# A change to a kernel

A Trainium2 kernel in raw Bass for eight cores. Each change is traced through the code before it is run; then its result is given, and at the end why.

## The inputs

From the reference program:

~~~python
kernel_name = 'mk_prb_d1_jaxref_1024_2b498a'
def setup_inputs(seed: int = 0):
    np.random.seed(seed)
    _w = jnp.asarray
    def _L0_attn_setup():
        import jax, jax.numpy as jnp
        import numpy as np
        B, S, D_IN, D_OUT = (4, 2048, 1024, 1024)
        key = jax.random.key(seed)
        ks = jax.random.split(key, 7)
        return {'X': jax.random.normal(ks[0], (B, S, D_IN), dtype=jnp.float32), 'Wq': jax.random.normal(ks[1], (D_IN, D_OUT), dtype=jnp.float32) * (1.0 / np.sqrt(D_IN)), 'bq': jax.random.normal(ks[2], (D_OUT,), dtype=jnp.float32) * 0.02, 'Wk': jax.random.normal(ks[3], (D_IN, D_OUT), dtype=jnp.float32) * (1.0 / np.sqrt(D_IN)), 'bk': jax.random.normal(ks[4], (D_OUT,), dtype=jnp.float32) * 0.02, 'Wv': jax.random.normal(ks[5], (D_IN, D_OUT), dtype=jnp.float32) * (1.0 / np.sqrt(D_IN)), 'bv': jax.random.normal(ks[6], (D_OUT,), dtype=jnp.float32) * 0.02}
    _L0_attn_in = _L0_attn_setup()
    def _L0_ffn_setup():
        import jax, jax.numpy as jnp
        import numpy as np
        EMB = 1024
        FF = 4 * EMB
        def _ternary(w):
            scale = jnp.maximum(jnp.mean(jnp.abs(w)), 1e-08)
            w_t = jnp.clip(jnp.round(w / scale), -1.0, 1.0)
            return w + jax.lax.stop_gradient(w_t - w)
        key = jax.random.key(seed)
        kx, k1, k2, kb1, kb2 = jax.random.split(key, 5)
        x = jax.random.normal(kx, (4, 2048, EMB), dtype=jnp.float32)
        lim1 = 1.0 / np.sqrt(EMB)
        lim2 = 1.0 / np.sqrt(FF)
        W1 = jax.random.uniform(k1, (FF, EMB), jnp.float32, -lim1, lim1)
        b1 = jax.random.uniform(kb1, (FF,), jnp.float32, -lim1, lim1)
        W2 = jax.random.uniform(k2, (EMB, FF), jnp.float32, -lim2, lim2)
        b2 = jax.random.uniform(kb2, (EMB,), jnp.float32, -lim2, lim2)
        return {'x': x, 'W1': W1, 'b1': b1, 'W2': W2, 'b2': b2}
    _L0_ffn_in = _L0_ffn_setup()
    _d = {
        "L0_attn_X": _L0_attn_in["X"],
        "L0_attn_Wq": _L0_attn_in["Wq"],
        "L0_attn_bq": _L0_attn_in["bq"],
        "L0_attn_Wk": _L0_attn_in["Wk"],
        "L0_attn_bk": _L0_attn_in["bk"],
        "L0_attn_Wv": _L0_attn_in["Wv"],
        "L0_attn_bv": _L0_attn_in["bv"],
        "L0_ffn_W1": _L0_ffn_in["W1"],
        "L0_ffn_b1": _L0_ffn_in["b1"],
        "L0_ffn_W2": _L0_ffn_in["W2"],
        "L0_ffn_b2": _L0_ffn_in["b2"],
    }
    _x0 = _d["L0_attn_X"]
    _d["L0_attn_X"] = jax.random.normal(jax.random.fold_in(jax.random.key(seed), 1), (16, 4096, 1024), dtype=_x0.dtype)
    del _x0
    return _d
~~~

## The kernel

This version passes the check below. Lines that stand in the diff are not repeated here, as marked.

~~~python
import numpy as np
import ml_dtypes
from contextlib import ExitStack
import concourse.bass as bass
import concourse.mybir as mybir
from concourse.bass_utils import run_bass_kernel_spmd
F32 = mybir.dt.float32
BF16 = mybir.dt.bfloat16
FP8 = mybir.dt.float8e4
AF = mybir.ActivationFunctionType
ALU = mybir.AluOpType
AX = mybir.AxisListType
D = 1024
FF = 4096
NJ = 8
NFT = 32
INV = 1.0 / 32.0
G = 8
NZ = 10
class Steps:
    def __init__(self, eng, sem):
        self.eng = eng
        self.sem = sem
        self.n = 0
    def mark(self, ins):
        ins.then_inc(self.sem, 1)
        self.n += 1
    def settle(self):
        self.eng.wait_ge(self.sem, self.n)
def build_program(nc, B, SEQ):
    NG = B * G
    NT = 4 * NG
    ROWS = B * SEQ
    assert SEQ == G * 512 and B == 2
    x_h = nc.dram_tensor("x", [ROWS, D], F32, kind="ExternalInput")
    wqt_h = nc.dram_tensor("wqt", [D, D], F32, kind="ExternalInput")
    wkt_h = nc.dram_tensor("wkt", [D, D], F32, kind="ExternalInput")
    wv_h = nc.dram_tensor("wv", [D, D], F32, kind="ExternalInput")
    w1t_h = nc.dram_tensor("w1t", [D, FF], F32, kind="ExternalInput")
    w2t_h = nc.dram_tensor("w2t", [FF, D], F32, kind="ExternalInput")
    bq_h = nc.dram_tensor("bq_l", [128, 8], F32, kind="ExternalInput")
    bk_h = nc.dram_tensor("bk_l", [128, 8], F32, kind="ExternalInput")
    b1_h = nc.dram_tensor("b1_l", [128, 32], F32, kind="ExternalInput")
    bv_h = nc.dram_tensor("bv_r", [1, D], F32, kind="ExternalInput")
    b2_h = nc.dram_tensor("b2_r", [1, D], F32, kind="ExternalInput")
    id_h = nc.dram_tensor("ident", [128, 128], BF16, kind="ExternalInput")
    tril_h = nc.dram_tensor("trilw", [128, 512], BF16, kind="ExternalInput")
    nmi_h = nc.dram_tensor("nm_init", [128, 32 * NZ], F32, kind="ExternalInput")
    zi_h = nc.dram_tensor("z_init", [128, 32 * NZ], F32, kind="ExternalInput")
    out_h = nc.dram_tensor("out", [ROWS, D], F32, kind="ExternalOutput")
    xs_h = nc.dram_tensor("xs", [G * 128, 4096], BF16, kind="Internal")
    ctx = ExitStack()
    def sb(name, shape, dt):
        return ctx.enter_context(nc.sbuf_tensor(name, shape, dt))
    def sem(name):
        return ctx.enter_context(nc.semaphore(name))
    xnt = sb("xnt", [128, G * 4096], BF16)
    w1s = sb("w1s", [128, NJ * FF], FP8)
    w2s = sb("w2s", [128, NFT * D], FP8)
    r1 = sb("r1", [128, 16384], BF16)
    r2 = sb("r2", [128, 9216], F32)
    r3 = sb("r3", [128, 2048], F32)
    b1l = sb("b1l", [128, 32], F32)
    bql = sb("bql", [128, 8], F32)
    bkl = sb("bkl", [128, 8], F32)
    bqb = sb("bqb", [128, 8], BF16)
    csb = sb("csb", [128, 8], F32)
    kap = sb("kap", [128, 1], F32)
    ident = sb("ident_sb", [128, 128], BF16)
    bst = sb("bst", [128, 4 * 12], F32)
    mv = sb("mv", [128, 4 * 2], F32)
    vpe = sb("vpe", [128, 4], F32)
    lnv = sb("lnv", [128, 4], F32)
    rstd = sb("rstd", [128, 4], F32)
    dd = sb("dd", [128, NT], F32)
    rr = sb("rr", [128, NT], F32)
    mrow = sb("mrow", [128, 32], F32)
    zrow = sb("zrow", [128, 32], F32)
    rz = sb("rz", [128, 32], F32)
    thr = sb("thr", [128, 4], F32)
    acc = sb("acc", [128, 64], F32)
    csum = sb("csum", [128, 2], F32)
    ones = sb("ones_sb", [128, 128], F32)
# ... lines 84 to 89 stand in the diff
    xld = r2[:, 0:4096]
    xnb = r2[:, 4096:6144].bitcast(BF16)
    stg = r2[:, 6144:9216]
    xo = r2[:, 0:5120]
    wv = r2[:, 5120:9216].bitcast(BF16)
    wbk = r3[:, 0:1024]
    trilw = r3[:, 1024:1280].bitcast(BF16)
    nm = r3[:, 1280:1280 + 32 * NZ]
    zc = r3[:, 1600:1600 + 32 * NZ]
    bvb = r3[:, 0:1024]
    b2b = r3[:, 1024:2048]
    ps = ctx.enter_context(nc.psum_tensor("ps", [128, 8 * 512], F32))
    def bank(b, w=512):
        return ps[:, b * 512:b * 512 + w]
# ... lines 104 to 112 stand in the diff
    d_wv = sem("d_wv")
    d_bb = sem("d_bb")
    d_xr = [sem(f"d_xr{i}") for i in range(8)]
    d_xo = [sem(f"d_xo{i}") for i in range(5)]
    d_out = [sem(f"d_out{i}") for i in range(5)]
    pe_t = sem("pe_t")
    pe_b = sem("pe_b")
    pe_a = sem("pe_a")
    pe_c = sem("pe_c")
    pe_q = sem("pe_q")
    pe_s = sem("pe_s")
    pe_r = sem("pe_r")
    pe_h = sem("pe_h")
# ... lines 126 to 131 stand in the diff
    a_q = sem("a_q")
    a_e = sem("a_e")
    a_abs = sem("a_abs")
    a_f = sem("a_f")
    a_h = sem("a_h")
    v_own = sem("v_own")
    v_bk = sem("v_bk")
    v_var = sem("v_var")
# ... lines 140 to 146 stand in the diff
    v_thr = sem("v_thr")
    v_w = sem("v_w")
    v_m = sem("v_m")
# ... lines 150 to 165 stand in the diff
            return w1t_h.ap()[j * 128:(j + 1) * 128, q * 1024:(q + 1) * 1024]
        return w2t_h.ap()[(k - 32) * 128:(k - 31) * 128, :]
    def w_dst(k):
# ... lines 169 to 200 stand in the diff
            sp.dma_start(xo[:, (k % 5) * 1024:(k % 5 + 1) * 1024], x_rows(q)).then_inc(d_xo[k % 5], 16)
        for k in range(5):
            load_xo(k)
        sp.wait_ge(v_fin, 2)
        sp.dma_start(bvb, bv_h.ap().to_broadcast([128, D])).then_inc(d_bb, 16)
        sp.dma_start(b2b, b2_h.ap().to_broadcast([128, D])).then_inc(d_bb, 16)
        for k in range(NT):
            q = 4 * order[k // 4] + k % 4
            sp.wait_ge(v_o, 2 * k + 2)
            sp.dma_start(out_h.ap()[q * 128:(q + 1) * 128, :], xo[:, (k % 5) * 1024:(k % 5 + 1) * 1024]
                         ).then_inc(d_out[k % 5], 16)
            if k % 4 == 3 and k // 4 < G:
                m = k // 4
                sp.wait_ge(pe_o, 2 * k + 2)
                sp.wait_ge(d_xs, 16 * G)
                sp.dma_start(xnt[:, m * 4096:(m + 1) * 4096], xs_h.ap()[m * 128:(m + 1) * 128, :]).then_inc(d_xr[m], 16)
            if k + 5 < NT:
                sp.wait_ge(d_out[k % 5], 16 * (k // 5 + 1))
                load_xo(k + 5)
# ... lines 220 to 243 stand in the diff
        for k in range(NT):
            gp.wait_ge(d_xo[k % 5], 16 * (k // 5 + 1))
            xt = xo[:, (k % 5) * 1024:(k % 5 + 1) * 1024]
            gp.tensor_tensor(xt, xt, b2b, ALU.add).then_inc(p_add, 1)
    def vector_prog(v):
# ... lines 249 to 258 stand in the diff
            own.settle()
            v.tensor_scalar(vpe[:], mv[:].rearrange("p (i k) -> p i k", k=2)[:, :, 1], 1e-5, None, ALU.add
                            ).then_inc(v_var, 1)
        def norm(n):
            v.wait_ge(a_rs, n + 1)
# ... lines 264 to 284 stand in the diff
                v.wait_ge(pe_t, q + 1)
                v.tensor_copy(slot[:, :, i * 128:(i + 1) * 128],
                              bank16(4 + q % 2).rearrange("p (j c) -> p j c", j=NJ)).then_inc(v_xt, 1)
        def term(n, m):
            b, g = divmod(n, G)
            c, qp = divmod(m - tb(n), 4)
            tile = 4 * g + qp
            w = 512 if c < g else (qp + 1) * 128
            src = bank(m % 4, w)
# ... lines 294 to 333 stand in the diff
            own.settle()
            own.mark(v.tensor_reduce(mrow[:], nm3, axis=AX.X, op=ALU.min))
            own.settle()
            v.tensor_tensor(nm3, nm3, mrow[:].unsqueeze(2).to_broadcast([128, 32, NZ]), ALU.subtract).then_inc(v_m, 1)
            v.wait_ge(a_f, b + 1)
            own.mark(v.tensor_tensor(zc, zc, nm, ALU.mult))
            own.settle()
            own.mark(v.tensor_reduce(zrow[:], zc3, axis=AX.X, op=ALU.add))
            own.settle()
            own.mark(v.reciprocal(rz[:], zrow[:]))
# ... lines 344 to 407 stand in the diff
        def rcol(k):
            c = 4 * order[k // 4] + k % 4
            return rr[:, c:c + 1]
        def xtile(k):
            return xo[:, (k % 5) * 1024:(k % 5 + 1) * 1024]
        def bias(k):
            v.wait_ge(p_add, k + 1)
            own.mark(v.scalar_tensor_tensor(xtile(k), bvb, rcol(k), xtile(k), ALU.mult, ALU.add))
        bias(0)
        for k in range(NT):
            v.wait_ge(pe_v, k + 1)
            own.settle()
            v.scalar_tensor_tensor(xtile(k), ps[:, 6 * 512:8 * 512], rcol(k), xtile(k), ALU.mult, ALU.add
                                   ).then_inc(v_v, 1)
            if k + 1 < NT:
                bias(k + 1)
            v.wait_ge(v_v, k + 1)
            for h in range(2):
                v.wait_ge(pe_o, 2 * k + h + 1)
                xh = xtile(k)[:, h * 512:(h + 1) * 512]
                v.tensor_tensor(xh, bank(2 * (k % 2) + h), xh, ALU.add).then_inc(v_o, 1)
    def scalar_prog(a):
        own = Steps(a, a_own)
        def rstds(n):
            a.wait_ge(v_var, n + 1)
            if n >= 1:
                a.wait_ge(v_xn, 4 * n)
            own.mark(a.activation(lnv[:], vpe[:], AF.Ln))
            own.settle()
            a.activation(rstd[:], lnv[:], AF.Exp, scale=-0.5).then_inc(a_rs, 1)
        def term(n, m):
            b, g = divmod(n, G)
            c, qp = divmod(m - tb(n), 4)
            w = 512 if c < g else (qp + 1) * 128
            col = (4 * g + qp) * NZ + (c if c < g else G)
            a.wait_ge(v_mx, m + 1)
# ... lines 444 to 495 stand in the diff
                a.wait_ge(pe_h, m + 1)
                a.activation(ht[:, f * 512:(f + 1) * 512], bank(4 + f % 2), AF.Gelu, bias=b1l[:, f:f + 1]).then_inc(a_h, 1)
    def tensor_prog(t):
        def transposes(n):
            for i in range(4):
                q = 4 * n + i
                t.wait_ge(v_xn, q + 1)
                if q >= 2:
                    t.wait_ge(v_xt, q - 1)
                for j in range(NJ):
                    k = t.transpose(bank16(4 + q % 2)[:, j * 128:(j + 1) * 128],
                                    xnb[:, i * 1024 + j * 128:i * 1024 + (j + 1) * 128], ident[:])
                k.then_inc(pe_t, 1)
        def queries(n):
            slot = (n % G) * 4096
# ... lines 511 to 516 stand in the diff
                    k = t.matmul(bank(6 + m % 2), aw[:, j * 1024 + e * 128:j * 1024 + (e + 1) * 128],
                                 xnt[:, slot + j * 512:slot + (j + 1) * 512], start=j == 0, stop=j == NJ - 1)
                k.then_inc(pe_q, 1)
        def scores(n, c):
            g = n % G
            for qp in range(4):
                m = tb(n) + 4 * c + qp
                w = 512 if c < g else (qp + 1) * 128
                if m >= 4:
                    t.wait_ge(a_e, m - 3)
                for j in range(NJ):
                    o = (n % 2) * 4096 + j * 512 + qp * 128
# ... lines 529 to 600 stand in the diff
            n = order[i]
            slot = (n % G) * 4096
            if n < G:
                t.wait_ge(d_xr[n], 16)
            for f in range(NFT):
                m = i * NFT + f
                if m >= 2:
                    t.wait_ge(a_h, m - 1)
                for j in range(NJ):
                    k = t.matmul(bank(4 + f % 2), w1s[:, j * FF + f * 128:j * FF + (f + 1) * 128],
                                 xnt[:, slot + j * 512:slot + (j + 1) * 512], start=j == 0, stop=j == NJ - 1)
                k.then_inc(pe_h, 1)
            for r in range(4):
                q = 4 * i + r
                if q == 0:
                    t.wait_ge(d_wv, 16)
                    t.wait_ge(a_e, tb(NG - 1) + 4 * G)
                else:
                    t.wait_ge(v_v, q)
                for h in range(2):
                    for j in range(NJ):
                        k = t.matmul(bank(6 + h), xnt[:, slot + j * 512 + r * 128:slot + j * 512 + (r + 1) * 128],
                                     wv[:, j * 1024 + h * 512:j * 1024 + (h + 1) * 512], start=j == 0, stop=j == NJ - 1)
                k.then_inc(pe_v, 1)
                if r == 0:
                    t.wait_ge(a_h, (i + 1) * NFT)
                for h in range(2):
                    if q >= 2:
                        t.wait_ge(v_o, 2 * (q - 2) + h + 1)
                    for f in range(NFT):
                        k = t.matmul(bank(2 * (q % 2) + h), ht[:, f * 512 + r * 128:f * 512 + (r + 1) * 128],
                                     w2s[:, f * 1024 + h * 512:f * 1024 + (h + 1) * 512], start=f == 0, stop=f == NFT - 1)
                    k.then_inc(pe_o, 1)
    blk = ctx.enter_context(nc.Block())
    blk.sync(sync_prog)
    blk.gpsimd(pool_prog)
    blk.vector(vector_prog)
    blk.scalar(scalar_prog)
    blk.tensor(tensor_prog)
    ctx.close()
    return nc
def _host_inputs(L0_attn_Wq, L0_attn_bq, L0_attn_Wk, L0_attn_bk, L0_attn_Wv, L0_attn_bv,
                 L0_ffn_W1, L0_ffn_b1, L0_ffn_W2, L0_ffn_b2):
    f32 = lambda a: np.ascontiguousarray(np.asarray(a, dtype=np.float32))
    trilw = np.ones((128, 512), dtype=ml_dtypes.bfloat16)
    trilw[:, 384:] = np.tril(np.ones((128, 128), dtype=ml_dtypes.bfloat16))
    nm_init = np.full((128, 32, NZ), 1e30, dtype=np.float32)
    z_init = np.zeros((128, 32, NZ), dtype=np.float32)
    for t in range(31):
        nm_init[:, t, NZ - 1] = 0.0
        z_init[:, t, NZ - 1] = 4096 - 128 * (t + 1)
    common = {
        "wqt": f32(np.asarray(L0_attn_Wq).T), "wkt": f32(np.asarray(L0_attn_Wk).T), "wv": f32(L0_attn_Wv),
        "w1t": f32(np.asarray(L0_ffn_W1).T), "w2t": f32(np.asarray(L0_ffn_W2).T),
        "bq_l": f32(np.asarray(L0_attn_bq).reshape(8, 128).T),
        "bk_l": f32(np.asarray(L0_attn_bk).reshape(8, 128).T),
        "b1_l": f32(np.asarray(L0_ffn_b1).reshape(32, 128).T),
        "bv_r": f32(np.asarray(L0_attn_bv).reshape(1, D)),
        "b2_r": f32(np.asarray(L0_ffn_b2).reshape(1, D)),
        "ident": np.eye(128, dtype=ml_dtypes.bfloat16),
        "trilw": trilw,
        "nm_init": nm_init.reshape(128, 32 * NZ),
        "z_init": z_init.reshape(128, 32 * NZ),
    }
    return common
def kernel(L0_attn_X, L0_attn_Wq, L0_attn_bq, L0_attn_Wk, L0_attn_bk,
           L0_attn_Wv, L0_attn_bv, L0_ffn_W1, L0_ffn_b1, L0_ffn_W2, L0_ffn_b2):
    NB, SEQ, _ = L0_attn_X.shape
    ncores = 8
    bpc = NB // ncores
    X = np.ascontiguousarray(np.asarray(L0_attn_X, dtype=np.float32)).reshape(NB * SEQ, D)
    common = _host_inputs(L0_attn_Wq, L0_attn_bq, L0_attn_Wk, L0_attn_bk, L0_attn_Wv,
                          L0_attn_bv, L0_ffn_W1, L0_ffn_b1, L0_ffn_W2, L0_ffn_b2)
    nc = bass.Bass("TRN2", target_bir_lowering=False)
    build_program(nc, bpc, SEQ)
    in_maps = []
    for c in range(ncores):
        m = dict(common)
        m["x"] = np.ascontiguousarray(X[c * bpc * SEQ:(c + 1) * bpc * SEQ, :])
        in_maps.append(m)
    res = run_bass_kernel_spmd(nc, in_maps, core_ids=list(range(ncores)))
    out = np.concatenate([np.asarray(r["out"]) for r in res.results], axis=0)
    return out.reshape(NB, SEQ, D)
~~~

## The check

Each version is built for the chip and then run in the instruction-level simulator with its race detector on. The run must end, and the outputs must be finite and agree with the reference within bounds. A version can fail by a data race, a semaphore race, a deadlock, NaN or inf, wrong values, a read of memory that it has not written, or a refusal by the build. The simulator fills memory that was never written with NaN and refuses most reads of bytes that still belong to an earlier tile.

## Change 1, to the kernel above

~~~diff
--- before.py
+++ after.py
@@ -84,6 +84,9 @@
     wq = w1s[:, 0:16384].bitcast(BF16)
     wk = w1s[:, 16384:32768].bitcast(BF16)
     bkb = w2s[:, 0:2048].bitcast(BF16)
+    wqf = xnt[:, 16384:32768].bitcast(F32)
+    wkf = [xnt[:, 8192:16384].bitcast(F32), w2s[:, 16384:32768].bitcast(F32)]
+    absb = w2s[:].bitcast(F32)
     aw = r1[:, 0:8192]
     qt = r1[:, 8192:16384]
     ht = r1
@@ -104,9 +107,11 @@
     def bank16(b):
         return ps[:, b * 512:(b + 1) * 512].bitcast(BF16)
     d_c = sem("d_c")
-    d_wq = [sem(f"d_wq{i}") for i in range(2)]
-    d_wk = [sem(f"d_wk{i}") for i in range(4)]
-    d_x = [sem(f"d_x{i}") for i in range(4)]
+    d_b = sem("d_b")
+    d_wq = [sem(f"d_wq{i}") for i in range(8)]
+    d_wk = [sem(f"d_wk{i}") for i in range(16)]
+    d_x = [sem(f"d_x{i}") for i in range(7)]
+    d_abs = [sem(f"d_abs{i}") for i in range(8)]
     d_stg = [sem(f"d_stg{i}") for i in range(3)]
     d_xs = sem("d_xs")
     d_ini = [sem("d_ini0"), sem("d_ini1")]
@@ -126,6 +131,8 @@
     pe_v = sem("pe_v")
     pe_o = sem("pe_o")
     a_own = sem("a_own")
+    a_wq = sem("a_wq")
+    a_dot = sem("a_dot")
     a_rs = sem("a_rs")
     a_a = sem("a_a")
     a_c = sem("a_c")
@@ -140,7 +147,8 @@
     v_xn = sem("v_xn")
     v_xt = sem("v_xt")
     v_wbk = sem("v_wbk")
-    v_dot = sem("v_dot")
+    v_wk = sem("v_wk")
+    v_kap = sem("v_kap")
     v_a = sem("v_a")
     v_mx = sem("v_mx")
     v_cs = sem("v_cs")
@@ -150,16 +158,20 @@
     v_fin = sem("v_fin")
     v_v = sem("v_v")
     v_o = sem("v_o")
+    p_wk = sem("p_wk")
+    p_dot = sem("p_dot")
     p_add = sem("p_add")
     def tb(n):
         b, g = divmod(n, G)
         return b * 4 * 36 + 2 * g * (g + 1)
-    def abs_tiles(m):
-        lo, hi = tb(1), tb(7)
-        return [k for k in range(64) if lo + k * (hi - 4 - lo) // 64 == m]
-    def tern_tiles(m):
-        lo, hi = tb(7) + 4, tb(15) + 24
-        return [k for k in range(64) if lo + k * (hi - lo) // 64 == m]
+    abs_terms = {}
+    for k in range(32):
+        abs_terms.setdefault(k * (tb(5) - 4) // 32, []).append(k)
+        abs_terms.setdefault(tb(5) + k * (tb(8) - tb(5) - 6) // 32, []).append(32 + k)
+    tern_terms = {}
+    tern_span = list(range(tb(5) + 1, tb(8) - 2)) + list(range(tb(11), tb(16) - 6))
+    for k in range(64):
+        tern_terms.setdefault(tern_span[k * len(tern_span) // 64], []).append(k)
     def w_src(k):
         if k < 32:
             j, q = divmod(k, 4)
@@ -169,32 +181,67 @@
         return w1s[:, k * 1024:(k + 1) * 1024] if k < 32 else w2s[:, (k - 32) * 1024:(k - 31) * 1024]
     def x_rows(q):
         return x_h.ap()[q * 128:(q + 1) * 128, :]
+    def x_slot(q):
+        return q % 7 if q < 28 else (q - 28) % 4
+    def x_use(q):
+        return q // 7 + 1 if q < 28 else 4 + (q - 28) // 4 + 1
+    def x_tile(q):
+        o = x_slot(q) * 1024 if x_slot(q) < 4 else 6144 + (x_slot(q) - 4) * 1024
+        return r2[:, o:o + 1024]
+    def ln_of(n):
+        g = n % G
+        if n + 3 < NG and n not in (G - 2, G - 1):
+            return [(n + 3, min(4, 4 * g + 4), min(8, 4 * g + 4))]
+        if n == G - 2:
+            return [(G + 1, 12, None)]
+        if n == G - 1:
+            return [(G + 1, None, 6), (G + 2, 20, 24)]
+        return []
+    def dots_in(n):
+        at = []
+        for m, _, kn in ln_of(n):
+            if kn is not None:
+                for i in range(4):
+                    k = kn + 4 + 2 * i
+                    if k < 4 * (n % G) + 4 and not (n == G - 1 and m == G + 2):
+                        at.append((4 * m + i, k))
+        return at
+    def dots_late(n):
+        early = [q for q, _ in dots_in(n)]
+        return [4 * m + i for m, _, kn in ln_of(n) if kn is not None for i in range(4) if 4 * m + i not in early]
+    A_REST = [(6, 0, 6), (7, 0, 7), (0, 1, 0), (1, 1, 1), (2, 1, 2), (3, 1, 3), (4, 1, 6), (5, 1, 7), (6, 1, 0), (7, 1, 1)]
     order = list(range(G, NG)) + list(range(G))
     def sync_prog(sp):
         def load_x(n):
-            for i in range(4):
-                q = 4 * n + i
-                if q >= 4:
-                    sp.wait_ge(v_dot, q - 3)
-                sp.dma_start(xld[:, i * 1024:(i + 1) * 1024], x_rows(q)).then_inc(d_x[i], 16)
-        load_x(0)
-        for dst, src in ((ident[:], id_h.ap()), (bql[:], bq_h.ap()), (bkl[:], bk_h.ap()), (b1l[:], b1_h.ap()),
-                         (trilw, tril_h.ap())):
-            sp.dma_start(dst, src).then_inc(d_c, 16)
+            for q in range(4 * n, 4 * n + 4):
+                if q >= 7:
+                    sp.wait_ge(a_dot, q - 7 + 1 if q < 32 else q - 4 + 1)
+                sp.dma_start(x_tile(q), x_rows(q)).then_inc(d_x[x_slot(q)], 16)
+        def keep(n):
+            sp.wait_ge(v_xt, 4 * n + 4)
+            sp.dma_start(xs_h.ap()[n * 128:(n + 1) * 128, :], xnt[:, n * 4096:(n + 1) * 4096]).then_inc(d_xs, 16)
+        for o in range(8):
+            sp.dma_start(wqf[:, o * 1024:(o + 1) * 1024], wqt_h.ap()[o * 128:(o + 1) * 128, :]).then_inc(d_wq[o], 16)
+        for o in range(8):
+            sp.dma_start(wkf[o // 4][:, (o % 4) * 1024 + 512:(o % 4) * 1024 + 1024],
+                         wkt_h.ap()[o * 128:(o + 1) * 128, 512:1024]).then_inc(d_wk[8 + o], 16)
         sp.dma_start(nm, nmi_h.ap()).then_inc(d_ini[0], 16)
         sp.dma_start(zc, zi_h.ap()).then_inc(d_ini[1], 16)
         load_x(1)
+        load_x(2)
+        keep(0)
+        keep(1)
+        load_x(3)
         for n in range(NG):
-            if n < G:
-                sp.wait_ge(v_xt, 4 * n + 4)
-                sp.dma_start(xs_h.ap()[n * 128:(n + 1) * 128, :], xnt[:, n * 4096:(n + 1) * 4096]).then_inc(d_xs, 16)
-            if n + 2 < NG:
-                load_x(n + 2)
+            if n + 2 < G:
+                keep(n + 2)
             if n == G - 1:
                 sp.wait_ge(v_fin, 1)
                 sp.dma_start(nm, nmi_h.ap()).then_inc(d_ini[0], 16)
                 sp.dma_start(zc, zi_h.ap()).then_inc(d_ini[1], 16)
-        sp.wait_ge(v_dot, NT)
+            if n + 4 < NG:
+                load_x(n + 4)
+        sp.wait_ge(a_dot, NT)
         sp.wait_ge(pe_t, NT)
         def load_xo(k):
             q = 4 * order[k // 4] + k % 4
@@ -220,24 +267,59 @@
         for s in range(5):
             sp.wait_ge(d_out[s], 16 * ((NT - 1 - s) // 5 + 1))
     def pool_prog(gp):
-        for i in range(2):
-            gp.dma_start(wq[:, i * 4096:(i + 1) * 4096].rearrange("p (o c) -> p o c", o=4),
-                         wqt_h.ap()[i * 512:(i + 1) * 512, :].rearrange("(o p) c -> p o c", p=128)).then_inc(d_wq[i], 16)
-        for i in range(4):
-            gp.dma_start(wk[:, i * 2048:(i + 1) * 2048].rearrange("p (o c) -> p o c", o=2),
-                         wkt_h.ap()[i * 256:(i + 1) * 256, :].rearrange("(o p) c -> p o c", p=128)).then_inc(d_wk[i], 16)
-        for k in range(128):
+        def products(n):
+            for i in range(4):
+                q = 4 * n + i
+                gp.wait_ge(v_xn, q + 1)
+                gp.tensor_tensor(x_tile(q), xnb[:, i * 1024:(i + 1) * 1024], wbk, ALU.mult).then_inc(p_dot, 1)
+        def load_abs(k):
+            if k >= 8:
+                gp.wait_ge(a_abs, k - 7)
+            s = (k + 1) % 8
+            gp.dma_start(absb[:, s * 1024:(s + 1) * 1024], w_src(k)).then_inc(d_abs[k % 8], 16)
+        def load_tern(k):
             if k >= 3:
-                if k - 3 < 64:
-                    gp.wait_ge(a_abs, k - 2)
-                else:
-                    gp.wait_ge(v_w, k - 3 - 63)
-            else:
-                gp.wait_ge(d_wk[3], 16)
-            gp.dma_start(stg[:, (k % 3) * 1024:(k % 3 + 1) * 1024], w_src(k % 64)).then_inc(d_stg[k % 3], 16)
+                gp.wait_ge(v_w, k - 2)
+            gp.dma_start(stg[:, (k % 3) * 1024:(k % 3 + 1) * 1024], w_src(k)).then_inc(d_stg[k % 3], 16)
+        for dst, src in ((bql[:], bq_h.ap()), (bkl[:], bk_h.ap())):
+            gp.dma_start(dst, src).then_inc(d_b, 16)
+        for q in range(4):
+            gp.dma_start(x_tile(q), x_rows(q)).then_inc(d_x[q], 16)
+        for dst, src in ((ident[:], id_h.ap()), (b1l[:], b1_h.ap()), (trilw, tril_h.ap())):
+            gp.dma_start(dst, src).then_inc(d_c, 16)
+        for o in range(8):
+            gp.wait_ge(d_wk[8 + o], 16)
+            gp.tensor_copy(wk[:, o * 1024 + 512:(o + 1) * 1024],
+                           wkf[o // 4][:, (o % 4) * 1024 + 512:(o % 4) * 1024 + 1024]).then_inc(p_wk, 1)
+        gp.wait_ge(p_wk, 8)
+        gp.wait_ge(v_wk, 8)
+        for k in range(7):
+            load_abs(k)
+        gp.wait_ge(v_wbk, 2)
+        products(0)
+        gp.wait_ge(pe_c, 2)
+        load_abs(7)
+        products(1)
+        products(2)
+        for n in range(NG):
+            if n == 5:
+                gp.wait_ge(a_dot, 28)
+                for k in range(3):
+                    load_tern(k)
+            for k in range(4 * (n % G) + 5):
+                for m, _, kn in ln_of(n):
+                    if k == kn:
+                        products(m)
+                if k < 4 * (n % G) + 4:
+                    for i in abs_terms.get(tb(n) + k, []):
+                        if i + 8 < 64:
+                            load_abs(i + 8)
+                    for i in tern_terms.get(tb(n) + k, []):
+                        if i + 3 < 64:
+                            load_tern(i + 3)
         gp.wait_ge(v_w, 64)
         gp.wait_ge(pe_t, NT)
-        gp.wait_ge(v_dot, NT)
+        gp.wait_ge(a_dot, NT)
         gp.dma_start(wv.rearrange("p (j c) -> p j c", j=NJ),
                      wv_h.ap().rearrange("(j p) c -> p j c", p=128)).then_inc(d_wv, 16)
         gp.wait_ge(d_bb, 32)
@@ -249,10 +331,10 @@
         own = Steps(v, v_own)
         def stats(n):
             for i in range(4):
-                v.wait_ge(d_x[i], 16 * (n + 1))
+                q = 4 * n + i
+                v.wait_ge(d_x[x_slot(q)], 16 * x_use(q))
                 for h in range(2):
-                    own.mark(v.bn_stats(bst[:, i * 12 + h * 6:i * 12 + h * 6 + 6],
-                                        xld[:, i * 1024 + h * 512:i * 1024 + (h + 1) * 512]))
+                    own.mark(v.bn_stats(bst[:, i * 12 + h * 6:i * 12 + h * 6 + 6], x_tile(q)[:, h * 512:(h + 1) * 512]))
             own.settle()
             for i in range(4):
                 own.mark(v.bn_aggr(mv[:, 2 * i:2 * i + 2], bst[:, i * 12:(i + 1) * 12]))
@@ -264,21 +346,16 @@
             for i in range(4):
                 if n >= 1:
                     v.wait_ge(pe_t, 4 * (n - 1) + i + 1)
-                    v.wait_ge(v_dot, 4 * (n - 1) + i + 1)
-                v.tensor_scalar(xnb[:, i * 1024:(i + 1) * 1024], xld[:, i * 1024:(i + 1) * 1024], mv[:, 2 * i:2 * i + 1],
+                    v.wait_ge(p_dot, 4 * (n - 1) + i + 1)
+                v.tensor_scalar(xnb[:, i * 1024:(i + 1) * 1024], x_tile(4 * n + i), mv[:, 2 * i:2 * i + 1],
                                 rstd[:, i:i + 1], ALU.subtract, ALU.mult).then_inc(v_xn, 1)
-        def dots(n):
-            for i in range(4):
-                q = 4 * n + i
-                v.wait_ge(v_xn, q + 1)
-                v.scalar_tensor_tensor(xld[:, i * 1024:(i + 1) * 1024], xnb[:, i * 1024:(i + 1) * 1024], 1.0, wbk,
-                                       ALU.bypass, ALU.mult, accum_out=dd[:, q:q + 1]).then_inc(v_dot, 1)
-            v.wait_ge(v_dot, 4 * n + 4)
-            own.mark(v.tensor_scalar(dd[:, 4 * n:4 * n + 4], dd[:, 4 * n:4 * n + 4], kap[:, 0:1], None, ALU.add))
         def evac_t(n):
             g = n % G
             if n >= G:
                 v.wait_ge(d_xs, 16 * (g + 1))
+            elif n >= 2:
+                v.wait_ge(a_wq, 8)
+                v.wait_ge(p_wk, 8)
             slot = xnt[:, g * 4096:(g + 1) * 4096].rearrange("p (j c) -> p j c", j=NJ)
             for i in range(4):
                 q = 4 * n + i
@@ -294,40 +371,37 @@
             v.wait_ge(pe_s, m + 1)
             col = tile * NZ + (c if c < g else G)
             if c == g:
+                v.wait_ge(a_dot, 4 * n + qp + 1)
                 own.mark(v.scalar_tensor_tensor(src, src, dd[:, 4 * n + qp:4 * n + qp + 1], trilw[:, 512 - w:512],
                                                 ALU.add, ALU.mult))
                 own.settle()
             v.reduce_max(nm[:, col:col + 1], src, axis=AX.X, negate=True).then_inc(v_mx, 1)
         def ternary(k):
-            n = 64 + k
-            src = stg[:, (n % 3) * 1024:(n % 3 + 1) * 1024]
+            src = stg[:, (k % 3) * 1024:(k % 3 + 1) * 1024]
             w = k // 32
-            v.wait_ge(d_stg[n % 3], 16 * (n // 3 + 1))
+            v.wait_ge(d_stg[k % 3], 16 * (k // 3 + 1))
             own.mark(v.tensor_scalar(w_dst(k), src, thr[:, 2 * w + 1:2 * w + 2], None, ALU.is_lt,
                                  saturate=False))
             own.settle()
             v.scalar_tensor_tensor(w_dst(k), src, thr[:, 2 * w:2 * w + 1], w_dst(k), ALU.is_gt, ALU.subtract,
                                    saturate=False
                                    ).then_inc(v_w, 1)
-        def thresholds():
-            v.wait_ge(a_abs, 64)
-            for w in range(2):
-                v.reduce_sum(csum[:, w:w + 1], acc[:, 32 * w:32 * w + 32], axis=AX.X).then_inc(v_cs, 1)
-            v.wait_ge(pe_r, 1)
+        def thresholds(w):
+            v.wait_ge(a_abs, 32 * w + 32)
+            v.reduce_sum(csum[:, w:w + 1], acc[:, 32 * w:32 * w + 32], axis=AX.X).then_inc(v_cs, 1)
+            v.wait_ge(pe_r, w + 1)
             nw = float(FF * D)
-            for w in range(2):
-                own.mark(v.tensor_scalar(thr[:, 2 * w:2 * w + 1], bank(4)[:, w:w + 1], 0.5 / nw, 0.5e-8, ALU.mult, ALU.max))
-            own.settle()
-            for w in range(2):
-                v.tensor_scalar(thr[:, 2 * w + 1:2 * w + 2], thr[:, 2 * w:2 * w + 1], -1.0, None, ALU.mult
-                                ).then_inc(v_thr, 1)
-            v.wait_ge(v_thr, 2)
+            own.mark(v.tensor_scalar(thr[:, 2 * w:2 * w + 1], bank(4, 1), 0.5 / nw, 0.5e-8, ALU.mult, ALU.max))
+            own.settle()
+            v.tensor_scalar(thr[:, 2 * w + 1:2 * w + 2], thr[:, 2 * w:2 * w + 1], -1.0, None, ALU.mult).then_inc(v_thr, 1)
+            v.wait_ge(v_thr, w + 1)
         def final(b):
             nm3 = nm.rearrange("p (t k) -> p t k", k=NZ)
             zc3 = zc.rearrange("p (t k) -> p t k", k=NZ)
             last = tb(b * G + G - 1) + 4 * G
             v.wait_ge(v_mx, last)
             v.wait_ge(a_e, last)
+            v.wait_ge(a_dot, (b + 1) * 32)
             own.settle()
             own.mark(v.tensor_tensor(nm3[:, :, 0:G], nm3[:, :, 0:G],
                                      dd[:, b * 32:b * 32 + 32].unsqueeze(2).to_broadcast([128, 32, G]), ALU.subtract))
@@ -344,64 +418,57 @@
             own.settle()
             v.tensor_tensor(rr[:, b * 32:b * 32 + 32], zrow[:], rz[:], ALU.mult).then_inc(v_fin, 1)
         own.mark(v.memset(ones[:], 1.0))
-        stats(0)
-        v.wait_ge(d_c, 16 * 5)
+        v.wait_ge(d_b, 32)
         own.mark(v.tensor_copy(bqb[:], bql[:]))
         v.tensor_copy(bkb.rearrange("p (o m) -> p o m", o=NJ), bkl[:].unsqueeze(2).to_broadcast([128, NJ, 128])
                       ).then_inc(v_bk, 1)
+        for o in range(8):
+            v.wait_ge(d_wk[o], 16)
+            v.tensor_copy(wk[:, o * 1024:o * 1024 + 512], wkf[o // 4][:, (o % 4) * 1024:(o % 4) * 1024 + 512]
+                          ).then_inc(v_wk, 1)
+        stats(0)
+        v.wait_ge(pe_b, 2)
+        for h in range(2):
+            v.tensor_scalar(wbk[:, h * 512:(h + 1) * 512], bank(6 + h), INV, None, ALU.mult).then_inc(v_wbk, 1)
+        v.wait_ge(pe_a, 6)
+        v.tensor_scalar(aw[:, 5 * 1024:5 * 1024 + 512], bank(5), INV, None, ALU.mult).then_inc(v_a, 1)
         norm(0)
         evac_t(0)
-        v.wait_ge(pe_b, 2)
-        for h in range(2):
-            own.mark(v.tensor_scalar(wbk[:, h * 512:(h + 1) * 512], bank(6 + h), INV, None, ALU.mult))
-        own.mark(v.tensor_scalar(kap[:], bank(5, 1), INV, None, ALU.mult))
-        own.settle()
-        v.tensor_copy(mrow[:, 0:1], kap[:]).then_inc(v_wbk, 1)
-        dots(0)
         stats(1)
+        v.wait_ge(pe_c, 2)
+        v.tensor_scalar(kap[:], bank(2)[:, 8:9], INV / D, None, ALU.mult).then_inc(v_kap, 1)
         norm(1)
-        for h in range(2):
-            for dt in range(1, 8, 2):
-                v.wait_ge(pe_a, 8 * h + dt + 1)
-                v.tensor_scalar(aw[:, dt * 1024 + h * 512:dt * 1024 + (h + 1) * 512], bank(dt), INV, None, ALU.mult
-                                ).then_inc(v_a, 1)
         evac_t(1)
-        dots(1)
+        stats(2)
+        norm(2)
+        v.wait_ge(d_c, 16 * 3)
         v.wait_ge(d_ini[0], 16)
         for n in range(NG):
             g = n % G
-            off = 4 * g
             if n == G:
                 v.wait_ge(d_ini[0], 32)
-            for k in range(off + 5):
-                if n != G - 1 and n + 2 < NG:
-                    if k == min(2, off):
-                        stats(n + 2)
-                    if k == min(4, off):
-                        norm(n + 2)
-                    if k == off and n != G - 2:
-                        evac_t(n + 2)
-                if n == G - 1:
-                    if k == 8:
-                        evac_t(G)
-                        dots(G)
-                        stats(G + 1)
-                    if k == 10:
-                        norm(G + 1)
-                    if k == 20:
-                        evac_t(G + 1)
-                if k == off + 4:
+            for k in range(4 * g + 5):
+                if k == 0 and n + 2 < NG and n not in (G - 2, G - 1):
+                    evac_t(n + 2)
+                if n == G - 1 and k == 4:
+                    evac_t(G)
+                if n == G - 1 and k == 16:
+                    evac_t(G + 1)
+                for m, ks, kn in ln_of(n):
+                    if k == ks:
+                        stats(m)
+                    if k == kn:
+                        norm(m)
+                if k == 4 * g + 4:
                     break
                 term(n, tb(n) + k)
-                for t in tern_tiles(tb(n) + k):
-                    ternary(t)
-            if n == G - 2:
-                thresholds()
-            elif n == G - 1:
-                dots(G + 1)
+                for i in tern_terms.get(tb(n) + k, []):
+                    ternary(i)
+            if n == 4:
+                thresholds(0)
+            if n == G - 1:
                 final(0)
-            elif n + 2 < NG:
-                dots(n + 2)
+                thresholds(1)
         final(1)
         v.wait_ge(d_bb, 32)
         v.wait_ge(v_fin, 2)
@@ -444,52 +511,70 @@
             a.activation(bank(m % 4, w), bank(m % 4, w), AF.Exp, bias=nm[:, col:col + 1], accum_out=zc[:, col:col + 1]
                          ).then_inc(a_e, 1)
         def absolute(k):
-            src = stg[:, (k % 3) * 1024:(k % 3 + 1) * 1024]
-            a.wait_ge(d_stg[k % 3], 16 * (k // 3 + 1))
+            s = (k + 1) % 8
+            src = absb[:, s * 1024:(s + 1) * 1024]
+            a.wait_ge(d_abs[k % 8], 16 * (k // 8 + 1))
             a.activation(src, src, AF.Abs, accum_out=acc[:, k:k + 1]).then_inc(a_abs, 1)
-        def queries(n):
+        def dot(q):
+            a.wait_ge(p_dot, q + 1)
+            a.activation(x_tile(q), x_tile(q), AF.Identity, bias=kap[:, 0:1], accum_out=dd[:, q:q + 1]).then_inc(a_dot, 1)
+        def queries(n, late):
             for e in range(8):
                 m = 8 * n + e
                 a.wait_ge(pe_q, m + 1)
                 a.activation(qt[:, (n % 2) * 4096 + e * 512:(n % 2) * 4096 + (e + 1) * 512], bank(6 + m % 2), AF.Identity,
                              bias=csb[:, e:e + 1]).then_inc(a_q, 1)
+                if e % 2 == 1 and e // 2 < len(late):
+                    dot(late[e // 2])
+        for o in range(8):
+            a.dma_start(wkf[o // 4][:, (o % 4) * 1024:(o % 4) * 1024 + 512], wkt_h.ap()[o * 128:(o + 1) * 128, 0:512]
+                        ).then_inc(d_wk[o], 16)
+        for o in range(8):
+            a.wait_ge(d_wq[o], 16)
+            a.activation(wq[:, o * 1024:(o + 1) * 1024], wqf[:, o * 1024:(o + 1) * 1024], AF.Copy).then_inc(a_wq, 1)
         rstds(0)
+        for i in range(5):
+            a.wait_ge(pe_a, i + 1)
+            a.activation(aw[:, i * 1024:i * 1024 + 512], bank(i), AF.Copy, scale=INV).then_inc(a_a, 1)
+        for i in range(10):
+            dt, h, b = A_REST[i]
+            a.wait_ge(pe_a, 6 + i + 1)
+            a.activation(aw[:, dt * 1024 + h * 512:dt * 1024 + (h + 1) * 512], bank(b), AF.Copy, scale=INV
+                         ).then_inc(a_a, 1)
+        a.wait_ge(pe_c, 1)
+        a.activation(csb[:], bank(2, 8), AF.Copy, scale=INV).then_inc(a_c, 1)
         rstds(1)
-        for h in range(2):
-            for dt in range(0, 8, 2):
-                a.wait_ge(pe_a, 8 * h + dt + 1)
-                a.activation(aw[:, dt * 1024 + h * 512:dt * 1024 + (h + 1) * 512], bank(dt), AF.Copy, scale=INV
-                             ).then_inc(a_a, 1)
-        a.wait_ge(pe_c, 1)
-        a.activation(csb[:], bank(0, 8), AF.Copy, scale=INV).then_inc(a_c, 1)
         a.wait_ge(a_c, 1)
-        queries(0)
-        queries(1)
+        a.wait_ge(v_kap, 1)
+        queries(0, [0, 1, 2, 3])
+        rstds(2)
+        queries(1, [4, 5, 6, 7])
         a.wait_ge(d_ini[1], 16)
         for n in range(NG):
             g = n % G
-            off = 4 * g
             if n == G:
                 a.wait_ge(d_ini[1], 32)
-            for k in range(off + 5):
-                if n != G - 1 and n + 2 < NG and k == min(2, off):
-                    rstds(n + 2)
-                if n == G - 1 and k == 8:
-                    rstds(G + 1)
-                if k == off + 4:
+            for k in range(4 * g + 5):
+                for m, ks, _ in ln_of(n):
+                    if k == ks:
+                        rstds(m)
+                if k == 4 * g + 4:
                     break
                 term(n, tb(n) + k)
-                for t in abs_tiles(tb(n) + k):
-                    absolute(t)
-            if n == G - 1:
-                queries(G)
-                queries(G + 1)
-            elif n != G - 2 and n + 2 < NG:
-                queries(n + 2)
+                for i in abs_terms.get(tb(n) + k, []):
+                    absolute(i)
+                for q, kd in dots_in(n):
+                    if kd == k:
+                        dot(q)
             if g == G - 1:
                 b = n // G
                 a.wait_ge(v_m, b + 1)
                 a.activation(nm, nm, AF.Exp, scale=-1.0).then_inc(a_f, 1)
+            if n == G - 1:
+                queries(G, dots_late(n))
+                queries(G + 1, [])
+            elif n != G - 2 and n + 2 < NG:
+                queries(n + 2, ([8, 9, 10, 11] if n == 0 else []) + dots_late(n))
         for i in range(NG):
             for f in range(NFT):
                 m = i * NFT + f
@@ -511,6 +596,12 @@
             t.wait_ge(v_xt, 4 * n + 4)
             for e in range(8):
                 m = 8 * n + e
+                if e == 4 and n == 0:
+                    transposes(1)
+                if e == 4 and n in (6, G):
+                    w = 0 if n == 6 else 1
+                    t.wait_ge(v_cs, w + 1)
+                    t.matmul(bank(4, 1), ones[:], csum[:, w:w + 1], start=True, stop=True).then_inc(pe_r, 1)
                 if m >= 2:
                     t.wait_ge(a_q, m - 1)
                 for j in range(NJ):
@@ -529,72 +620,71 @@
                     k = t.matmul(bank(m % 4, w), qt[:, o:o + 128], xnt[:, c * 4096 + j * 512:c * 4096 + j * 512 + w],
                                  start=j == 0, stop=j == NJ - 1)
                 k.then_inc(pe_s, 1)
-        t.wait_ge(d_c, 16 * 5)
-        transposes(0)
         t.wait_ge(v_bk, 1)
-        t.wait_ge(v_xt, 4)
-        for i in range(2):
-            t.wait_ge(d_wq[i], 16)
-        for h in range(2):
-            for o in range(NJ):
+        for o in range(NJ):
+            t.wait_ge(a_wq, o + 1)
+            t.wait_ge(v_wk, o + 1)
+            for h in range(2):
                 k = t.matmul(bank(6 + h), bkb[:, o * 128:(o + 1) * 128], wq[:, o * 1024 + h * 512:o * 1024 + (h + 1) * 512],
                              start=o == 0, stop=o == NJ - 1)
-        k.then_inc(pe_b, 1)
-        for o in range(NJ):
-            k = t.matmul(bank(5, 1), bkb[:, o * 128:(o + 1) * 128], bqb[:, o:o + 1], start=o == 0, stop=o == NJ - 1)
-        k.then_inc(pe_b, 1)
-        for o in range(NJ):
-            if o % 2 == 0:
-                t.wait_ge(d_wk[o // 2], 16)
-            for dt in range(8):
-                if o == 0 and dt == 5:
-                    t.wait_ge(v_wbk, 1)
+                if o == NJ - 1:
+                    k.then_inc(pe_b, 1)
+            for dt in range(6):
                 k = t.matmul(bank(dt), wq[:, o * 1024 + dt * 128:o * 1024 + (dt + 1) * 128], wk[:, o * 1024:o * 1024 + 512],
                              start=o == 0, stop=o == NJ - 1)
                 if o == NJ - 1:
                     k.then_inc(pe_a, 1)
-        for dt in range(8):
-            if dt % 2 == 0:
-                t.wait_ge(a_a, dt // 2 + 1)
+        t.wait_ge(p_wk, 8)
+        for i in range(10):
+            dt, h, b = A_REST[i]
+            if i < 2:
+                t.wait_ge(v_wbk, i + 1)
+            elif i < 6:
+                t.wait_ge(a_a, i - 1)
             else:
-                t.wait_ge(v_a, dt // 2 + 1)
+                t.wait_ge(a_a, 5 + i - 6 + 1)
             for o in range(NJ):
-                k = t.matmul(bank(dt), wq[:, o * 1024 + dt * 128:o * 1024 + (dt + 1) * 128],
-                             wk[:, o * 1024 + 512:o * 1024 + 1024], start=o == 0, stop=o == NJ - 1)
+                k = t.matmul(bank(b), wq[:, o * 1024 + dt * 128:o * 1024 + (dt + 1) * 128],
+                             wk[:, o * 1024 + h * 512:o * 1024 + (h + 1) * 512], start=o == 0, stop=o == NJ - 1)
             k.then_inc(pe_a, 1)
-        t.wait_ge(a_a, 5)
+            if i == 7:
+                t.wait_ge(d_c, 16 * 3)
+                t.wait_ge(v_a, 1)
+                t.wait_ge(a_a, 5)
+                transposes(0)
+        t.wait_ge(a_a, 5 + 4 + 1)
         for e in range(8):
             for o in range(NJ):
-                k = t.matmul(bank(0)[:, e:e + 1], wk[:, o * 1024 + e * 128:o * 1024 + (e + 1) * 128], bqb[:, o:o + 1],
+                k = t.matmul(bank(2)[:, e:e + 1], wk[:, o * 1024 + e * 128:o * 1024 + (e + 1) * 128], bqb[:, o:o + 1],
                              start=o == 0, stop=o == NJ - 1)
         k.then_inc(pe_c, 1)
-        t.wait_ge(a_a, 8)
-        t.wait_ge(v_a, 8)
-        transposes(1)
+        for o in range(NJ):
+            k = t.matmul(bank(2)[:, 8:9], bkb[:, o * 128:(o + 1) * 128], bqb[:, o:o + 1], start=o == 0, stop=o == NJ - 1)
+        k.then_inc(pe_c, 1)
+        t.wait_ge(a_a, 15)
         queries(0)
         queries(1)
         t.wait_ge(a_c, 1)
+        t.wait_ge(v_kap, 1)
         for n in range(NG):
             g = n % G
-            t.wait_ge(a_q, 8 * n + 8)
             for c in range(g + 1):
+                if c == 0 and n + 2 < NG and n not in (G - 2, G - 1):
+                    if n + 2 >= 7:
+                        t.wait_ge(v_thr, 1 if n < G else 2)
+                    transposes(n + 2)
                 if n == G - 1:
-                    if c == 2:
+                    if c == 1:
                         transposes(G)
-                    if c == 5:
+                    if c == 4:
                         transposes(G + 1)
-                elif n != G - 2 and n + 2 < NG and c == g:
-                    transposes(n + 2)
+                if c == 0:
+                    t.wait_ge(a_q, 8 * n + 8)
                 scores(n, c)
-            if n == G - 2:
-                t.wait_ge(v_cs, 2)
-                t.wait_ge(v_xt, 4 * G)
-                t.matmul(bank(4)[:, 0:2], ones[:], csum[:, 0:2], start=True, stop=True).then_inc(pe_r, 1)
-                t.wait_ge(v_thr, 2)
-            elif n == G - 1:
+            if n == G - 1:
                 queries(G)
                 queries(G + 1)
-            elif n + 2 < NG:
+            elif n != G - 2 and n + 2 < NG:
                 queries(n + 2)
         t.wait_ge(v_w, 64)
         for i in range(NG):
~~~

### Trace

1. Hunks in order.
- New views: `wqf` (xnt bf16 columns 16384-32767, slots 4-7), `wkf` (xnt slots 2-3, and w2s bytes 16384-32767), `absb` (all of w2s as 8 slots of 1024 F32).
- Semaphores: `d_wq` 8, `d_wk` 16, `d_x` 7, `d_abs` 8, plus `d_b`, `a_wq`, `a_dot`, `v_wk`, `v_kap`, `p_wk`, `p_dot`. `v_dot` goes.
- Schedules: `abs_terms`, `tern_terms`, `x_slot`, `x_use`, `x_tile`, `ln_of`, `dots_in`, `dots_late`, `A_REST`.
- Sync: weight and x loads, `keep`. Pool: products, abs and ternary loads, wk casts.
- Vector: stats, norm, evac, per-weight thresholds, term wait. Scalar: casts, dots, A copies. Tensor: A order, transposes moved to c == 0.

2. x slots. `x_tile` offsets: slots 0-3 at 0-4095; slots 4-6 at 6144-9215, which is `stg`. q=0..27 use seven slots; q=28..31 take slots 0..3 with use 5; q=63 takes slot 3, use 4+8+1=13. Slots 0-3 each receive q, q+7, q+14, q+21, so four uses before q=28. Counts agree. Reuse wait: q=28 waits `a_dot` 22, meaning q=21 done, slot 0. q=31 waits 25, q=24 in slot 3. q=32 waits 29, q=28. Good, provided `a_dot` increments in q order.

3. Order of dots on ScalarE. Queries(0,[0..3]), queries(1,[4..7]). n=0: `ln_of(0)` = [(3,4,4)]; kn=4, k=8 is not below 4, so none are in; late = 12..15. After n=0: queries(2,[8..11]+[12..15]), a list of eight, but `e // 2 < len(late)` with e odd runs only late[0..3], that is 8..11. Are 12..15 lost?

4. That question is tested: late for n=0 is dots_late(0)=[12,13,14,15], so the list has 8 entries, and `if e % 2 == 1 and e // 2 < len(late)` gives e//2 = 0,1,2,3 only. n=1: `ln_of(1)` = [(4,min(4,8),min(8,8))] = (4,4,8). Off limit 8: k=12 is not below 8, so late = 16..19. n=2: (5,4,8); limit 12; k=12 fails; late 20..23. n=3: (6,4,8), limit 16: k=12,14 in for q=24,25; late 26,27. n=4: (7,4,8), limit 20: k=12,14,16,18 all in, 28..31. No list printed contains 12..15 other than n=0's. The precedence must be checked: `([8, 9, 10, 11] if n == 0 else []) + dots_late(n)` concatenates.

5. Does `ln_of(0)` truly give kn=4? `min(8, 4*g+4)` with g=0 is 4. `norm(3)` on VectorE runs at k=4, before the break, so products(3) happen. `dots_in(0)`: i=0 gives k=8; 8<4 is false. So 12..15 sit in late at positions 4..7 and e//2 never reaches 4. Could the scalar changes to `queries` run anything outside the visible loop? The function body is printed whole: activation, then the dot line, eight trips. Four dots per call at most. The dots of tiles 12..15 are therefore never issued.

6. Consequences. `a_dot` total is 60 at most, short of NT=64. SP: `load_x(n+4)` at q=19 waits `a_dot` 13; the counts come from whichever dots run. After 8..11 the count is 12. The next dots run in queries(3) (n=1, q=16..19), which wait `p_dot` 17. Product 16 needs `v_xn` 17, norm(4), stats(4), x tiles 16..19, loaded by SP.

7. Those loads: `load_x(3)` covers 12..15 before the loop; at n=0 `load_x(4)` covers q=16..19 with waits q-6: 10, 11, 12, 13. q=19 waits 13, but 12 dots have been issued. VectorE stats(4) falls at n=1, k=4, waiting `d_x[5]` for q=19 (19%7=5, use 3, 48). ScalarE at n=1, k=4 reaches `rstds(4)`, waiting `v_var` 5, which follows stats(4). ScalarE cannot reach queries(3) and its dots before that. VectorE waits on SP, SP waits on `a_dot` 13, ScalarE waits on VectorE: a closed ring.

8. Another order might still break the ring: does any other dot come earlier? dots_in(1): kn=8, k=12 not below 8, none. `term` for n=1 has no dot. VectorE's term(n, m) with c == g also waits `a_dot >= 4n+qp+1`: n=1, qp=3 needs 8; n=2 needs 12; n=3 needs 16. None supplies dots. So the ring stands on every schedule, if execution reaches it.

9. What runs before it. PSUM: `bank(2)[:, 8:9]` matmul with start after `pe_c` 1 clears the bits of bank 2, not the data, and touches a different column, while ScalarE reads `csb` from `bank(2, 8)` after `pe_c` 1. The second TensorE group writes bank 2 while ScalarE may read it. Can the two overlap unordered? The columns are disjoint (0-7 against 8), yet the Trainium skill's PSUM page says different columns of one bank × quadrant still collide for a TensorE write and a ScalarE read. The lines are `k.then_inc(pe_c, 1)`, then the second loop with no wait, against `a.wait_ge(pe_c, 1)` and `a.activation(csb[:], bank(2, 8), ...)`.

10. Timing of that pair: ScalarE arrives at `pe_c` 1 after ten A copies, the last gated on `pe_a` 16; the 64 narrow matmuls of csum follow that, so ScalarE is already waiting. The second group has eight one-column matmuls immediately after the increment. The overlap is plausible on real timing, and no semaphore orders the pair. The old code did its kap group in bank 5 with `csb` in bank 0, so this sharing is new. VectorE's `kap` read, on bank 2 as well, waits `pe_c` 2.

11. Does a race detector working on bytes see it? The bytes differ: columns 0-7 against column 8. Only a bank-level rule would flag it. Whether the check applies that rule is not shown by the code; the collision stays possible, not certain.

12. Other startup places. `wqf` in slots 4-7 and `wkf[0]` in slots 2-3: evac_t(n>=2) waits `a_wq` 8 and `p_wk` 8, and VectorE's own `v_wk` casts are covered by its wait for `pe_b` 2, since TensorE waits `v_wk` 8 before the matmuls that raise it. `absb` slot s=(k+1)%8: k=0..6 use slots 1-7, bytes 4096 onward, over `wkf[1]` after `p_wk` 8 and `v_wk` 8; k=7 uses slot 0, which is `bkb`'s 4096 bytes, after `pe_c` 2. Closed. products(1) needs norm(1), which waits `p_dot` 1..4 from products(0). Closed.

13. Weighing: the four dropped dots stall SP at q=19 on every schedule, and VectorE, ScalarE, Pool and TensorE follow. The bank 2 sharing comes earlier but is on disjoint bytes and rests on a bank-level rule. The forecast is a hang in the n=1 group, with the bank 2 conflict as the rival outcome.

Verdict before the run: it deadlocks (chance of passing: 4 in 100).

### Result

The version failed with a data race.

~~~text
PsumBankConflict: PSUM bank conflict (core 0): Activation READ(ps) and the earlier PE WRITE(ps) both use PSUM bank 2, partitions 0-31, and nothing orders them: the earlier instruction is PE instruction #248 and engine Activation is only synchronized with PE instructions through #240.
Prior Instruction I-5957 :  PE Matmult out=[dt.float32@ps_set+1032:[[4096, 128], [1, 1]]] in=[dt.bfloat16@bqb_set+7:[[8, 128], [1, 1]], dt.bfloat16@w2s_set+896:[[16384, 128], [1, 128]]] start_tensor_calc=False stop_tensor_calc=True tile_size=(128, 128) tile_position=(0, 0)  update:S[pe_c]++1
Current Instruction I-3482 : ACT Activation out=[dt.float32@csb_set:[[8, 128], [1, 8]]] in=[dt.float32@ps_set+1024:[[4096, 128], [1, 8]], 0, 0.03125, 0] func=ActivationFunctionType.Copy  update:S[a_c]++1
~~~

## Trying a fix

Steps 9 and 10 found it: PE #248 ends the column 8 group, while ACT's `csb` read is ordered only through #240. ACT needs `pe_c` 2; VectorE's `kap` read needs `a_c` 1. Dots 12-15 and earlier startup rings over seven x slots are mended too.

~~~diff
--- before.py
+++ after.py
@@ -435,7 +435,8 @@
         norm(0)
         evac_t(0)
+        v.wait_ge(pe_c, 2)
+        v.wait_ge(a_c, 1)
+        v.tensor_scalar(kap[:], bank(2)[:, 8:9], INV / D, None, ALU.mult).then_inc(v_kap, 1)
         stats(1)
-        v.wait_ge(pe_c, 2)
-        v.tensor_scalar(kap[:], bank(2)[:, 8:9], INV / D, None, ALU.mult).then_inc(v_kap, 1)
         norm(1)
         evac_t(1)
@@ -542,12 +543,14 @@
             a.activation(aw[:, dt * 1024 + h * 512:dt * 1024 + (h + 1) * 512], bank(b), AF.Copy, scale=INV
                          ).then_inc(a_a, 1)
-        a.wait_ge(pe_c, 1)
+        a.wait_ge(pe_c, 2)
         a.activation(csb[:], bank(2, 8), AF.Copy, scale=INV).then_inc(a_c, 1)
-        rstds(1)
         a.wait_ge(a_c, 1)
         a.wait_ge(v_kap, 1)
-        queries(0, [0, 1, 2, 3])
+        for q in range(4):
+            dot(q)
+        rstds(1)
+        queries(0, [4, 5, 6, 7])
         rstds(2)
-        queries(1, [4, 5, 6, 7])
+        queries(1, [8, 9, 10, 11])
         a.wait_ge(d_ini[1], 16)
         for n in range(NG):
@@ -575,5 +578,5 @@
                 queries(G + 1, [])
             elif n != G - 2 and n + 2 < NG:
-                queries(n + 2, ([8, 9, 10, 11] if n == 0 else []) + dots_late(n))
+                queries(n + 2, dots_late(n))
         for i in range(NG):
             for f in range(NFT):
~~~

Bank 2 passes from PE to ACT to VectorE in order. Tiles 7, 11 and 15 need dots 0, 4 and 8, which now precede `rstds(1)`, `rstds(2)` and `rstds(3)`; `kap` precedes `stats(1)`. Every late list has at most four entries, and the dots count 64 in order. The new `a_c` wait closes no ring, since the `csb` copy needs only `pe_c` 2. The risk is another fault in the untested schedules or left-out lines. Chance of passing: 77 in 100.

The patched version stopped with an error in the simulator.

~~~text
RuntimeError: Attempt to update semaphore #126 d_x0 but it's being used by a software dma
~~~

### A second try, on top of the first

The bank 2 conflict is no longer reported; the simulator now stops on a fault it hid, one the first patch did not address. `pool_prog` loads tiles 0-3 with `gp.dma_start(...).then_inc(d_x[q], 16)`, a software DMA on `d_x0` to `d_x3`. `load_x` in `sync_prog` later increments the same four, first at tile 7, where `x_slot(7)` is 0. The change set this up by issuing the first four loads from Pool. No printed semaphore but these four takes increments from both Pool and SP DMAs. The Pool loads need semaphores of their own, and `x_use` must then count only SP's loads: one fewer on slots 0-3. Moving the loads to SP would also do, but would undo their early issue from Pool.

~~~diff
--- before.py
+++ after.py
@@ -112,4 +112,5 @@
     d_wk = [sem(f"d_wk{i}") for i in range(16)]
     d_x = [sem(f"d_x{i}") for i in range(7)]
+    d_xp = [sem(f"d_xp{i}") for i in range(4)]
     d_abs = [sem(f"d_abs{i}") for i in range(8)]
     d_stg = [sem(f"d_stg{i}") for i in range(3)]
@@ -185,5 +186,5 @@
         return q % 7 if q < 28 else (q - 28) % 4
     def x_use(q):
-        return q // 7 + 1 if q < 28 else 4 + (q - 28) // 4 + 1
+        return q // 7 + (1 if x_slot(q) >= 4 else 0) if q < 28 else 4 + (q - 28) // 4
     def x_tile(q):
         o = x_slot(q) * 1024 if x_slot(q) < 4 else 6144 + (x_slot(q) - 4) * 1024
@@ -285,5 +286,5 @@
             gp.dma_start(dst, src).then_inc(d_b, 16)
         for q in range(4):
-            gp.dma_start(x_tile(q), x_rows(q)).then_inc(d_x[q], 16)
+            gp.dma_start(x_tile(q), x_rows(q)).then_inc(d_xp[q], 16)
         for dst, src in ((ident[:], id_h.ap()), (b1l[:], b1_h.ap()), (trilw, tril_h.ap())):
             gp.dma_start(dst, src).then_inc(d_c, 16)
@@ -333,5 +334,8 @@
             for i in range(4):
                 q = 4 * n + i
-                v.wait_ge(d_x[x_slot(q)], 16 * x_use(q))
+                if q < 4:
+                    v.wait_ge(d_xp[q], 16)
+                else:
+                    v.wait_ge(d_x[x_slot(q)], 16 * x_use(q))
                 for h in range(2):
                     own.mark(v.bn_stats(bst[:, i * 12 + h * 6:i * 12 + h * 6 + 6], x_tile(q)[:, h * 512:(h + 1) * 512]))
~~~

Tiles 0-3 wait for 16 on their own `d_xp`. On slot 0, tiles 7, 14, 21 and 28 wait for 16, 32, 48 and 64, and tile 60 for 192; slots 4-6 keep their counts. Each reload still waits for `a_dot`, so no uncounted increment comes early. Four more semaphores should fit in the 256 on the core, of which some are reserved. The risk left is a later fault in the long schedule that this early stop may have hidden. Chance of passing: 77 in 100.

The patched version passed the check.

The run confirms that the patched version, not run on a chip, finishes with no conflict, hang or semaphore refusal reported. It cures the bank 2 fault by ordering all three engines. No run tested the reordered dots or the late list alone, so the hangs they address are argued from the code. It gives up some overlap: `csb` waits for the kap group, `stats(1)` follows kap, and dots 0-3 leave `queries(0, ...)`.

## Why change 1 failed

The deciding rule comes from the message and from the Trainium skill's PSUM page: a TensorE write and a ScalarE read of one bank and quadrant must be ordered, whatever the columns. Two engines' reads must be ordered too, which is why VectorE's kap read needs its own wait. Before the change kap went to `bank(5, 1)` and csb came from `bank(0, 8)`, so the two never shared a bank.

The second run showed another rule: the simulator refuses an SP DMA's update of a semaphore that a software DMA is using. A DMA issued from Pool is a software one, and one issued from SP is not. Before the change every load on `d_x` was issued from SP.

A chip could be harmed by the first fault: that page measures collisions at disjoint columns, with an error status and mostly wrong reads. Whether these two short accesses would overlap was not run.

The trace in hindsight. Step 13 ranked wrongly. Steps 9 and 10 had found the exact pair, but step 11 argued that "The bytes differ: columns 0-7 against column 8" and called the bank rule unshown. The check lists a data race among the failures, and step 9 had cited the bank × quadrant rule. The detector objects to missing order, so timing was beside the point, and the pair stands in the setup.

The dropped dots of steps 3 to 5 hold by the code. Steps 7 and 13 place the hang too late, and steps 2 and 12 missed an earlier ring. The load of q=7 waits for `a_dot` 1, which `dot(0)` gives inside `queries(0, [0, 1, 2, 3])`. ScalarE runs `rstds(1)` before that, `rstds(1)` waits for `stats(1)`, and `stats(1)` waits for q=7. VectorE also computed kap, which that dot needs, only after `stats(1)`. By the printed code q=19 is never reached. That hang was not run. The patched version opens the ring by putting kap ahead of `stats(1)` and dots 0 to 3 ahead of `rstds(1)`.

Step 2 checked the counts on the x slots but not which engine's DMAs raise them, so it passed over the semaphores that Pool and SP shared.

Step 10's claim that ScalarE is already waiting is unproven, as TensorE waits only for `a_a` 10; the narrow matmuls that it calls csum are those of `csb`. In step 12, `bkb` is 2048 bytes, not 4096.

To carry over. When a change packs a second TensorE result into a PSUM bank that another engine evacuates, check for a wait between the two by bank and quadrant, not by column, and rank an unordered pair in the setup ahead of a later hang. When it moves some loads to Pool, check that no semaphore counts both Pool's and SP's DMAs.
